# A change to a kernel

A Trainium2 kernel in Tile for eight cores. Each change is traced through the code before it is run; then its result is given, and at the end why.

## The inputs

From the reference program:

~~~python
kernel_name = 'mk_flamingo_gated_d1_seqx_r2_dc914b'
~~~

The reference program's inputs, by name, type and shape, before any split over the cores:

~~~text
x: bfloat16 [4, 2048, 512]
ctx_768: bfloat16 [4, 154, 384]
g_xattn: bfloat16 [1]
g_ffn: bfloat16 [1]
L0_xattn_Wq: bfloat16 [512, 1024]
L0_xattn_Wk: bfloat16 [384, 1024]
L0_xattn_Wv: bfloat16 [384, 1024]
L0_xattn_Wo: bfloat16 [1024, 512]
L0_xattn_bo: bfloat16 [512]
L0_ffn_router_w: bfloat16 [512, 8]
L0_ffn_w1: bfloat16 [8, 512, 2048]
L0_ffn_w2: bfloat16 [8, 2048, 512]
~~~

## The kernel

This version passes the check below.

~~~python
from contextlib import ExitStack
from concourse import mybir, bass
ALU = mybir.AluOpType
ACT = mybir.ActivationFunctionType
AX = mybir.AxisListType
ENG = mybir.EngineType
BF = mybir.dt.bfloat16
F32 = mybir.dt.float32
I32 = mybir.dt.int32
PSUM = bass.MemoryType.PSUM
NT = 8
D = 512
H = 16
KEYS = 154
REM = KEYS - 128
RW = 516
GROUPS = [list(range(8))]
REACH = 60.0
def input_shard_spec():
    eight = ("core_a", "core_b", "hbm")
    return {
        "x": (("core_a", "core_b"), "hbm", None),
        "ctx_768": (("core_a", "core_b"), None, None),
        "L0_ffn_w1": (eight, None, None),
        "L0_ffn_w2": (eight, None, None),
    }
def kernel(tc, ins, outs):
    with tc.manual_schedule():
        _body(tc, ins, outs)
def _body(tc, ins, outs):
    nc = tc.nc
    x = ins["x"][:].rearrange("b s d -> (b s) d")
    ctx = ins["ctx_768"][:].rearrange("b s d -> (b s) d")
    wq, wk, wv, wo = (ins["L0_xattn_W" + c][:] for c in "qkvo")
    bo = ins["L0_xattn_bo"][:]
    rw = ins["L0_ffn_router_w"][:]
    w1 = ins["L0_ffn_w1"][:].rearrange("e d f -> (e d) f")
    w2 = ins["L0_ffn_w2"][:].rearrange("e f d -> (e f) d")
    out = outs[0][:].rearrange("b s d -> (b s) d")
    ag = nc.dram_tensor("ag_rows", [NT * 8 * 128, RW], BF)
    agt = ag[:].rearrange("(t r p) d -> t p r d", t=NT, r=8)
    es = ExitStack()
    const = es.enter_context(tc.tile_pool(name="const", bufs=1))
    work = es.enter_context(tc.tile_pool(name="work", bufs=2))
    early_cm = tc.tile_pool(name="early", bufs=1)
    early = early_cm.__enter__()
    pick_in = const.tile([128, 8, NT], BF, name="pick_in")
    xt = early.tile([128, NT, D], BF, name="xt")
    ctx_s = early.tile([128, 2, 384], BF, name="ctx_s")
    wk_s = early.tile([128, 3, 1024], BF, name="wk_s")
    wq_s = early.tile([128, 4, 1024], BF, name="wq_s")
    wv_s = early.tile([128, 3, 1024], BF, name="wv_s")
    gx = early.tile([128, 2], BF, name="gx")
    bo_s = early.tile([128, D], BF, name="bo_s")
    rw_s = early.tile([128, 4, 8], BF, name="rw_s")
    wo_s = const.tile([128, 8, D], BF, name="wo_s")
    w1_s = const.tile([128, 4, 2048], BF, name="w1_s")
    w2_s = const.tile([128, 16, D], BF, name="w2_s")
    xv = x.rearrange("(t p) d -> p t d", p=128)
    wqv = wq.rearrange("(k p) n -> p k n", p=128)
    nc.scalar.preload_act_table_set("natural_log_exp_and_others")
    diff = early.tile([128, 128], BF, name="diff")
    nc.gpsimd.iota(diff[:], pattern=[[1, 128]], base=0, channel_multiplier=-1,
                   allow_small_or_imprecise_dtypes=True)
    nc.scalar.dma_start(out=ctx_s[0:REM, 1], in_=ctx[128:KEYS])
    nc.scalar.dma_start(out=ctx_s[:, 0], in_=ctx[0:128])
    nc.sync.dma_start(out=xt[:, 0:2], in_=xv[:, 0:2])
    nc.sync.dma_start(out=wk_s[:], in_=wk.rearrange("(k p) n -> p k n", p=128))
    nc.sync.dma_start(out=xt[:, 2:4], in_=xv[:, 2:4])
    nc.sync.dma_start(out=wq_s[:, :, 0:512], in_=wqv[:, :, 0:512])
    nc.sync.dma_start(out=wq_s[:, :, 512:1024], in_=wqv[:, :, 512:1024])
    nc.sync.dma_start(out=xt[:, 4:8], in_=xv[:, 4:8])
    nc.sync.dma_start(out=wv_s[:], in_=wv.rearrange("(k p) n -> p k n", p=128))
    nc.sync.dma_start(out=wo_s[:], in_=wo.rearrange("(k p) n -> p k n", p=128))
    nc.sync.dma_start(out=w1_s[:], in_=w1.rearrange("(k p) f -> p k f", p=128))
    nc.sync.dma_start(out=w2_s[:], in_=w2.rearrange("(k p) d -> p k d", p=128))
    eps = const.tile([128, 1], F32, name="eps")
    nc.gpsimd.memset(eps[:], 1e-5)
    ident = const.tile([128, 128], BF, name="ident")
    nc.vector.tensor_scalar(ident[:], diff[:], 0.0, None, ALU.is_equal)
    kr = const.tile([128, 8, 64], BF, name="kr")
    nc.gpsimd.memset(kr[:], 0.0)
    nc.gpsimd.dma_start(out=gx[:, 0:1], in_=ins["g_xattn"][:].rearrange("(o f) -> o f", o=1).to_broadcast([128, 1]))
    nc.gpsimd.dma_start(out=gx[:, 1:2], in_=ins["g_ffn"][:].rearrange("(o f) -> o f", o=1).to_broadcast([128, 1]))
    nc.gpsimd.dma_start(out=bo_s[:], in_=bo.rearrange("(o d) -> o d", o=1).to_broadcast([128, D]))
    nc.gpsimd.dma_start(out=rw_s[:], in_=rw.rearrange("(k p) e -> p k e", p=128))
    ones = const.tile([128, 128], BF, name="ones")
    nc.gpsimd.memset(ones[:], 1.0)
    vr = const.tile([128, 4, 4, 65], BF, name="vr")
    nc.gpsimd.memset(vr[:], 0.0)
    for j in range(4):
        nc.gpsimd.memset(vr[32 * j:32 * j + REM, :, j, 64:65], 1.0)
    vm = const.tile([128, H, 65], BF, name="vm")
    nc.gpsimd.memset(vm[:, :, 64:65], 1.0)
    halves = early.tile([128, 2], BF, name="halves")
    nc.gpsimd.memset(halves[:], 0.0)
    nc.gpsimd.memset(halves[0:64, 0:1], 1.0)
    nc.gpsimd.memset(halves[64:128, 1:2], 1.0)
    big = early.tile([128, 2], BF, name="big")
    nc.gpsimd.memset(big[:], 0.0)
    nmt = const.tile([128, NT * 128], BF, name="nmt")
    nc.gpsimd.memset(nmt[:], 0.0)
    bo_t = early.tile([128, D], F32, name="bo_t")
    ht = early.tile([128, 4, NT * 128], BF, name="ht")
    xb = const.tile([128, NT, D], F32, name="xb")
    qt = const.tile([128, 8, NT * 128], BF, name="qt")
    kt = const.tile([128, 8, KEYS], BF, name="kt")
    ctxt = early.tile([128, 3, KEYS], BF, name="ctxt")
    x1 = [const.tile([128, D], BF, name=f"x1_{t}") for t in range(NT)]
    auxb = const.tile([128, NT, 4], BF, name="auxb")
    pick = const.tile([128, NT], BF, name="pick")
    es1 = ExitStack()
    cc = es1.enter_context(tc.collective(replica_groups=GROUPS, shared_outs=[ag[:], pick_in[:]], sems=2))
    s_pick, s_row = cc.sems
    def rstd_of(mv, rstd, tag):
        n = mv.shape[1]
        ln = work.tile([128, n, 1], F32, name="ln", tag="ln" + tag)
        nc.scalar.activation(ln[:], mv[:, :, 1:2], ACT.Ln, bias=eps[:])
        nc.scalar.activation(rstd, ln[:], ACT.Exp, scale=-0.5)
    def moments(src, mv, tag):
        st = work.tile([128, 6], F32, name="st", tag="st" + tag, bufs=4)
        nc.vector.bn_stats(st[:], src)
        nc.vector.bn_aggr(mv, st[:])
    psa = ExitStack()
    ps1 = psa.enter_context(tc.tile_pool(name="ps_one", bufs=2, space=PSUM))
    pss = psa.enter_context(tc.tile_pool(name="ps_s", bufs=1, space=PSUM))
    pst = psa.enter_context(tc.tile_pool(name="ps_st", bufs=2, space=PSUM))
    mv1 = early.tile([128, NT, 2], F32, name="mv1")
    rs1 = early.tile([128, NT, 1], F32, name="rs1")
    hbs = {}
    def norm_stats(t0):
        for t in range(t0, t0 + 2):
            moments(xt[:, t], mv1[:, t], "a")
        rstd_of(mv1[:, t0:t0 + 2], rs1[:, t0:t0 + 2], "a")
    def norm_apply(t):
        hb = early.tile([128, D], BF, name="hb", bufs=4)
        nc.vector.tensor_scalar(hb[:], xt[:, t], mv1[:, t, 0:1], rs1[:, t], ALU.subtract, ALU.mult)
        hbs[t] = hb
    def norm_turn(t):
        tp = ps1.tile([128, 4, 128], BF, name="tp", tag="one")
        for k in range(4):
            nc.tensor.transpose(tp[:, k], hbs[t][:, k * 128:(k + 1) * 128], ident[:])
        nc.vector.tensor_copy(ht[:, :, t * 128:(t + 1) * 128], tp[:])
    def queries(ch, m, copy):
        qp = ps1.tile([128, D], F32, name="qp", tag="one")
        for k in range(4):
            nc.tensor.matmul(qp[:], lhsT=wq_s[:, k, m * 128:(m + 1) * 128],
                             rhs=ht[:, k, ch * 512:(ch + 1) * 512], start=(k == 0), stop=(k == 3))
        copy(qt[:, m, ch * 512:(ch + 1) * 512], qp[:])
    def keys(m0, n):
        kp = pst.tile([128, n, KEYS], F32, name="kp", tag="st")
        for m in range(m0, m0 + n):
            for k in range(3):
                nc.tensor.matmul(kp[:, m - m0], lhsT=wk_s[:, k, m * 128:(m + 1) * 128], rhs=ctxt[:, k],
                                 start=(k == 0), stop=(k == 2))
        nc.scalar.copy(kt[:, m0:m0 + n], kp[:])
        nc.gpsimd.tensor_copy(kr[0:64, m0:m0 + n, 0:REM], kt[0:64, m0:m0 + n, 128:KEYS])
        nc.gpsimd.tensor_copy(kr[64:128, m0:m0 + n, 32:32 + REM], kt[64:128, m0:m0 + n, 128:KEYS])
    def vals(c):
        vp = pst.tile([128, 2, D], F32, name="vp", tag="st")
        for k in range(3):
            nc.tensor.matmul(vp[:, 0], lhsT=ctxt[:, k, 0:128], rhs=wv_s[:, k, c * 512:(c + 1) * 512],
                             start=(k == 0), stop=(k == 2))
        for k in range(3):
            for j in range(4):
                nc.tensor.matmul(vp[32 * j:32 * j + REM, 1], lhsT=ctxt[:, k, 128:KEYS],
                                 rhs=wv_s[:, k, c * 512:(c + 1) * 512], start=(k == 0), stop=(k == 2),
                                 tile_position=(0, 32 * j))
        nc.scalar.copy(vm[:, 8 * c:8 * c + 8, 0:64], vp[:, 0].rearrange("p (h d) -> p h d", d=64))
        for j in range(4):
            nc.scalar.copy(
                vr[32 * j:32 * j + REM, 2 * c:2 * c + 2, j, 0:64],
                vp[32 * j:32 * j + REM, 1].rearrange("p (g j d) -> p g j d", g=2, j=4)[:, :, j])
    gram = pss.tile([128, 8, 64], F32, name="gram", tag="sp")
    gs = early.tile([128, 8, 64], BF, name="gs")
    ku = early.tile([128, 8, KEYS], BF, name="ku")
    def gram_of(m):
        for k in range(4):
            for b in range(2):
                w = wq_s[:, k, (2 * m + b) * 64:(2 * m + b + 1) * 64]
                nc.tensor.matmul(gram[64 * b:64 * b + 64, m], lhsT=w, rhs=w, start=(k == 0), stop=(k == 3))
    def gram_keys(m0, n):
        up = pst.tile([128, n, KEYS], F32, name="up", tag="st")
        for m in range(m0, m0 + n):
            for b in range(2):
                r = slice(64 * b, 64 * b + 64)
                nc.tensor.matmul(up[r, m - m0], lhsT=gs[r, m], rhs=kt[r, m], start=True, stop=True)
        nc.vector.tensor_tensor(ku[:, m0:m0 + n], up[:], kt[:, m0:m0 + n], ALU.mult)
    def lengths():
        sq = pst.tile([128, 2, 8, 2], F32, name="sq", tag="st")
        for m in range(8):
            nc.tensor.matmul(sq[:, 0, m], lhsT=ku[:, m, 0:128], rhs=halves[:], start=True, stop=True)
            nc.tensor.matmul(sq[0:REM, 1, m], lhsT=ku[:, m, 128:KEYS], rhs=halves[:], start=True, stop=True)
        nc.vector.tensor_reduce(big[:, 0:1], sq[:, 0].rearrange("p m b -> p (m b)"), AX.X, ALU.max)
        nc.vector.tensor_reduce(big[0:REM, 1:2], sq[0:REM, 1].rearrange("p m b -> p (m b)"), AX.X, ALU.max)
    wide = const.tile([1, 1], I32, name="wide")
    def compare():
        bt = pst.tile([1, 2, 128], BF, name="bt", tag="st")
        for i in range(2):
            nc.tensor.transpose(bt[:, i], big[:, i:i + 1], ident[:])
        top = early.tile([1, 1], F32, name="top")
        nc.vector.tensor_reduce(top[:], bt[:].rearrange("o i p -> o (i p)"), AX.X, ALU.max)
        nc.vector.tensor_single_scalar(wide[:], top[:], (REACH * 8.0) ** 2 / D, op=ALU.is_ge)
    norm_stats(0)
    for k in range(3):
        cp = ps1.tile([128, KEYS], BF, name="cp", tag="one")
        nc.tensor.transpose(cp[:, 0:128], ctx_s[:, 0, k * 128:(k + 1) * 128], ident[:])
        nc.tensor.transpose(cp[:, 128:KEYS], ctx_s[0:REM, 1, k * 128:(k + 1) * 128], ident[0:REM, 0:REM])
        nc.vector.tensor_copy(ctxt[:, k], cp[:])
    norm_apply(0)
    norm_apply(1)
    keys(0, 3)
    norm_turn(0)
    norm_turn(1)
    norm_stats(2)
    keys(3, 3)
    norm_apply(2)
    norm_apply(3)
    keys(6, 2)
    norm_turn(2)
    norm_turn(3)
    queries(0, 0, nc.scalar.copy)
    queries(0, 1, nc.scalar.copy)
    norm_stats(4)
    for m in range(4):
        gram_of(m)
    queries(0, 2, nc.scalar.copy)
    queries(0, 3, nc.scalar.copy)
    norm_apply(4)
    norm_apply(5)
    for m in range(4, 8):
        gram_of(m)
    nc.scalar.copy(gs[:], gram[:])
    queries(0, 4, nc.scalar.copy)
    norm_stats(6)
    queries(0, 5, nc.scalar.copy)
    gram_keys(0, 3)
    norm_turn(4)
    norm_apply(6)
    norm_apply(7)
    gram_keys(3, 3)
    queries(0, 6, nc.scalar.copy)
    gram_keys(6, 2)
    norm_turn(5)
    queries(0, 7, nc.scalar.copy)
    lengths()
    norm_turn(6)
    norm_turn(7)
    vals(0)
    compare()
    flag = nc.values_load(wide[:], engines=[ENG.PE, ENG.DVE], min_val=0, max_val=1)
    vals(1)
    sel_m = const.tile([128, 8, 128], BF, name="sel_m")
    nc.gpsimd.tensor_scalar(
        sel_m[0:64], ident[0:64, 0:16:2].unsqueeze(2).to_broadcast([64, 8, 128]), -1.0, None, ALU.mult)
    nc.gpsimd.tensor_scalar(
        sel_m[64:128], ident[64:128, 65:80:2].unsqueeze(2).to_broadcast([64, 8, 128]), -1.0, None, ALU.mult)
    sel_r = const.tile([128, 8, 2, 32], BF, name="sel_r")
    nc.gpsimd.memset(sel_r[:], 0.0)
    nc.gpsimd.tensor_scalar(
        sel_r[0:64, :, :, 0:REM],
        ident[0:64, 0:16].rearrange("p (a b) -> p a b", b=2).unsqueeze(3).to_broadcast([64, 8, 2, REM]),
        -1.0, None, ALU.mult)
    nm = const.tile([128, 128], BF, name="nm")
    def row_max(t):
        tsl = slice(t * 128, (t + 1) * 128)
        nc.vector.memset(nm[:], 0.0)
        for h0, n in ((0, 6), (6, 6), (12, 4)):
            sp = pst.tile([128, 2, 512], F32, name="sp", tag="st")
            for i in range(n):
                h = h0 + i
                b, j = i % 2, i // 2
                r = 64 * (h % 2)
                nc.tensor.matmul(sp[:, b, j * KEYS:(j + 1) * KEYS], lhsT=qt[r:r + 64, h // 2, tsl],
                                 rhs=kt[r:r + 64, h // 2], start=True, stop=True)
            nc.vector.tensor_reduce(
                nm[:, h0:h0 + n].rearrange("p (j b) -> p b j", b=2),
                sp[:, :, 0:(n // 2) * KEYS].rearrange("p b (j s) -> p b j s", s=KEYS),
                AX.X, ALU.max)
        nc.vector.tensor_copy(nm[:, 64:80], nm[:, 0:16])
        np_ = ps1.tile([128, 128], BF, name="np_", tag="one")
        nc.tensor.transpose(np_[:], nm[:], ident[:])
        nc.vector.tensor_copy(nmt[:, tsl], np_[:])
    def guard(ch):
        with tc.If(flag > 0):
            for t in range(4 * ch, 4 * ch + 4):
                row_max(t)
    pt = [[None] * 8, [None] * 8]
    pr = [[None] * 2, [None] * 2]
    pools = {}
    def probs(ch, j):
        csl = slice(ch * 512, (ch + 1) * 512)
        sp = pst.tile([128, 2, 512], F32, name="stp", tag="st")
        for b in range(2):
            r = 64 * b
            nc.tensor.matmul(sp[:, b], lhsT=kt[r:r + 64, j, 0:128], rhs=qt[r:r + 64, j, csl],
                             start=True, stop=False)
        for b in range(2):
            r = 64 * b
            nc.tensor.matmul(sp[:, b], lhsT=sel_m[r:r + 64, j], rhs=nmt[r:r + 64, csl],
                             start=False, stop=True)
        p = pools["att"].tile([128, 2, 512], BF, name="pt", bufs=16)
        nc.scalar.activation(p[:], sp[:], ACT.Exp, scale=0.125)
        pt[ch][j] = p
    def probs_rem(ch, gg):
        csl = slice(ch * 512, (ch + 1) * 512)
        sp = pst.tile([128, 2, 512], F32, name="srp", tag="st")
        for i in range(2):
            for b in range(2):
                pair = 2 * (2 * gg + i) + b
                nc.tensor.matmul(sp[64 * b:64 * b + 64, i], lhsT=kr[:, pair], rhs=qt[:, pair, csl],
                                 start=True, stop=False)
            for b in range(2):
                pair = 2 * (2 * gg + i) + b
                nc.tensor.matmul(sp[64 * b:64 * b + 64, i], lhsT=sel_r[:, pair].rearrange("p a b -> p (a b)"),
                                 rhs=nmt[:, csl], start=False, stop=True)
        p = pools["att"].tile([128, 2, 512], BF, name="pr", bufs=4)
        nc.scalar.activation(p[:], sp[:], ACT.Exp, scale=0.125)
        pr[ch][gg] = p
    o_sb, ots, x1ts, sts = {}, {}, {}, {}
    def values(t, pool, tag, g0):
        ch = t // 4
        lsl = slice((t % 4) * 128, (t % 4 + 1) * 128)
        if g0 == 0:
            o_sb[t] = pools["att"].tile([128, H, 64], BF, name="o_s", bufs=2)
        av = pool.tile([128, 2, 512], F32, name="av", tag=tag)
        for i in range(2):
            g = g0 + i
            nc.tensor.matmul(av[:, i, 0:260], lhsT=pr[ch][g // 2][:, g % 2, lsl],
                             rhs=vr[:, g].rearrange("p j d -> p (j d)"), start=True, stop=False,
                             skip_group_check=True)
            for jj in range(4):
                h = 4 * g + jj
                nc.tensor.matmul(av[:, i, jj * 65:(jj + 1) * 65], lhsT=pt[ch][h // 2][:, h % 2, lsl],
                                 rhs=vm[:, h], start=False, stop=(jj == 3), skip_group_check=True)
        avv = av[:, :, 0:260].rearrange("p i (j d) -> p i j d", d=65)
        rec = work.tile([128, 2, 4, 1], F32, name="rec")
        nc.vector.reciprocal(rec[:], avv[:, :, :, 64:65])
        nc.vector.tensor_tensor(
            o_sb[t][:, 4 * g0:4 * g0 + 8].rearrange("p (i j) d -> p i j d", i=2), avv[:, :, :, 0:64],
            rec[:].to_broadcast([128, 2, 4, 64]), ALU.mult)
    def turn(t, op_):
        for m in range(8):
            nc.tensor.transpose(op_[:, m], o_sb[t][:, 2 * m:2 * m + 2].rearrange("p h d -> p (h d)"), ident[:])
        ot = pools["att"].tile([128, 8, 128], BF, name="ot", bufs=2)
        nc.scalar.copy(ot[:], op_[:])
        ots[t] = ot
    def project(t):
        wp = ps1.tile([128, D], F32, name="wp", tag="one")
        for m in range(8):
            nc.tensor.matmul(wp[:], lhsT=ots[t][:, m], rhs=wo_s[:, m], start=(m == 0), stop=(m == 7))
        nc.vector.scalar_tensor_tensor(x1[t][:], wp[:], tg[:, 0:1], xb[:, t], ALU.mult, ALU.add)
        row_inc.append(cc.remote_dma_broadcast_einops(
            agt[t][:, :, 0:D], x1[t][:], remote_sem=s_row, repeat="R p f -> S p R f"))
        moments(x1[t][:], mv2[:, t], "b")
        if t % 2 == 1:
            rstd_of(mv2[:, t - 1:t + 1], aux[:, t - 1:t + 1, 2:3], "b")
    row_inc = []
    mv2 = const.tile([128, NT, 2], F32, name="mv2")
    aux = const.tile([128, NT, 4], F32, name="aux")
    lg = const.tile([128, NT, 8], F32, name="lg")
    nc.gpsimd.memset(auxb[:], 0.0)
    def turn_x1(t, xp):
        for k in range(4):
            nc.tensor.transpose(xp[:, k], x1[t][:, k * 128:(k + 1) * 128], ident[:])
        x1t = pools["att"].tile([128, 4, 128], BF, name="x1t", bufs=2)
        nc.scalar.copy(x1t[:], xp[:])
        x1ts[t] = x1t
    def route(t):
        lp = ps1.tile([128, 8], F32, name="lp", tag="one")
        for q in range(8):
            nc.tensor.matmul(lp[:], lhsT=x1ts[t][:, q % 4], rhs=rwh[:, q // 4, q % 4],
                             start=(q == 0), stop=(q == 7))
        nc.vector.tensor_scalar(lg[:, t], lp[:], aux[:, t, 2:3], None, ALU.mult)
    def choose(t0, n):
        ts = slice(t0, t0 + n)
        lm = work.tile([128, n, 1], F32, name="lm")
        nc.vector.tensor_reduce(lm[:], lg[:, ts], AX.X, ALU.max)
        ld = work.tile([128, n, 8], F32, name="ld")
        nc.vector.tensor_tensor(ld[:], lg[:, ts], lm[:].to_broadcast([128, n, 8]), ALU.subtract)
        eq = work.tile([128, n, 8], F32, name="eq")
        nc.vector.scalar_tensor_tensor(eq[:], ld[:], 0.0, erev[:, 0:n], ALU.is_ge, ALU.mult)
        nc.vector.tensor_reduce(pick[:, ts].unsqueeze(2), eq[:], AX.X, ALU.max)
        ex = work.tile([128, n, 8], F32, name="ex")
        nc.scalar.activation(ex[:], ld[:], ACT.Exp)
        inc = None
        if t0 + n == NT:
            nc.scalar.preload_act_table_set("gelu_apprx_tanh_and_others")
            inc = cc.remote_dma_broadcast_einops(
                pick_in[:], pick[:], remote_sem=s_pick, repeat="R p f -> S p R f")
        sm = work.tile([128, n, 1], F32, name="sm")
        nc.vector.tensor_reduce(sm[:], ex[:], AX.X, ALU.add)
        nc.vector.reciprocal(sm[:], sm[:])
        nc.vector.tensor_copy(auxb[:, ts, 1:2], mv2[:, ts, 0:1])
        nc.vector.tensor_copy(auxb[:, ts, 2:3], aux[:, ts, 2:3])
        nc.vector.tensor_scalar(auxb[:, ts, 0:1], sm[:], tg[:, 1:2], None, ALU.mult)
        for t in range(t0, t0 + n):
            row_inc.append(cc.remote_dma_broadcast_einops(
                agt[t][:, :, D:RW], auxb[:, t], remote_sem=s_row, repeat="R p f -> S p R f"))
        return inc
    guard(0)
    tg = const.tile([128, 2], F32, name="tg")
    att_cm = tc.tile_pool(name="att", bufs=2)
    pools["att"] = att_cm.__enter__()
    def small_consts():
        nc.vector.tensor_scalar(tg[:], gx[:], 30.0, None, ALU.min)
        nc.scalar.activation(tg[:], tg[:], ACT.Exp, scale=2.0)
        yield
        nc.vector.tensor_scalar(tg[:], tg[:], 1.0, None, ALU.add)
        nc.vector.reciprocal(tg[:], tg[:])
        nc.vector.tensor_scalar(tg[:], tg[:], -2.0, 1.0, ALU.mult, ALU.add)
        nc.vector.tensor_scalar(bo_t[:], bo_s[:], tg[:, 0:1], None, ALU.mult)
        for t in range(NT):
            nc.gpsimd.tensor_tensor(xb[:, t], xt[:, t], bo_t[:], ALU.add)
        yield
        rm = pss.tile([128, 8], F32, name="rm", tag="sp")
        for k in range(4):
            nc.tensor.matmul(rm[:], lhsT=ones[:], rhs=rw_s[:, k], start=(k == 0), stop=(k == 3))
        rmean = work.tile([128, 8], F32, name="rmean", bufs=1)
        nc.vector.tensor_scalar(rmean[:], rm[:], 1.0 / D, None, ALU.mult)
        rwc = work.tile([128, 4, 8], F32, name="rwc", bufs=1)
        nc.vector.tensor_tensor(rwc[:], rw_s[:], rmean[:].unsqueeze(1).to_broadcast([128, 4, 8]), ALU.subtract)
        nc.vector.tensor_copy(rwh[:, 0], rwc[:])
        nc.vector.tensor_tensor(rwh[:, 1], rwc[:], rwh[:, 0], ALU.subtract)
        yield
        nc.vector.tensor_scalar(uinc[:], diff[:], 0.0, None, ALU.is_ge)
        nc.vector.tensor_scalar(uexc[:], diff[:], 0.0, None, ALU.is_gt)
        yield
        nc.vector.tensor_scalar(sup[:], diff[:], 1.0, None, ALU.is_equal)
        nc.vector.tensor_tensor(step[:], ident[:], sup[:], ALU.subtract)
        yield
    rwh = const.tile([128, 2, 4, 8], BF, name="rwh")
    uinc = const.tile([128, 128], BF, name="uinc")
    uexc = const.tile([128, 128], BF, name="uexc")
    sup = const.tile([128, 128], BF, name="sup")
    step = const.tile([128, 128], BF, name="step")
    slot_f = const.tile([128, 1024], F32, name="slot_f")
    slot_b = const.tile([64, 256], BF, name="slot_b")
    slotp = const.tile([128, NT], F32, name="slotp")
    erev = const.tile([128, 4, 8], F32, name="erev")
    steps = small_consts()
    for j in range(0, 8, 2):
        queries(1, j, nc.vector.tensor_copy)
        queries(1, j + 1, nc.vector.tensor_copy)
        probs(0, j)
        next(steps, None)
        probs(0, j + 1)
        next(steps, None)
    nc.gpsimd.iota(slot_f[:], pattern=[[1, 1024]], base=0, channel_multiplier=0,
                   allow_small_or_imprecise_dtypes=True)
    nc.gpsimd.iota(slot_b[:], pattern=[[1, 256]], base=0, channel_multiplier=0,
                   allow_small_or_imprecise_dtypes=True)
    nc.gpsimd.iota(slotp[:], pattern=[[128, NT]], base=0, channel_multiplier=1,
                   allow_small_or_imprecise_dtypes=True)
    nc.gpsimd.iota(erev[:], pattern=[[0, 4], [-1, 8]], base=8, channel_multiplier=0,
                   allow_small_or_imprecise_dtypes=True)
    wcol = const.tile([128, 2], BF, name="wcol")
    ci = const.tile([128, 4], I32, name="ci")
    nc.gpsimd.iota(ci[:, 0:1], pattern=[[0, 1]], base=0, channel_multiplier=1)
    nc.vector.tensor_single_scalar(ci[:, 1:2], ci[:, 0:1], 63, op=ALU.bitwise_and)
    nc.vector.tensor_single_scalar(ci[:, 2:3], ci[:, 1:2], 3, op=ALU.arith_shift_right)
    nc.vector.tensor_single_scalar(ci[:, 3:4], ci[:, 0:1], 7, op=ALU.bitwise_and)
    cf = const.tile([128, 4], F32, name="cf")
    nc.vector.tensor_copy(cf[:], ci[:])
    nc.vector.tensor_copy(wcol[:, 0:1], cf[:, 1:2])
    nc.vector.tensor_scalar(wcol[:, 1:2], cf[:, 3:4], 8.0, cf[:, 2:3], ALU.mult, ALU.add)
    dw = pss.tile([128, 2], F32, name="dw", tag="sp")
    nc.tensor.matmul(dw[:], lhsT=step[:], rhs=wcol[:], start=True, stop=True)
    nc.vector.tensor_copy(wcol[:], dw[:])
    pid = nc.vector.partition_id()
    mine = const.tile([128, 1], F32, name="mine")
    nc.vector.tensor_copy(mine[:], erev[:, 0, bass.ds(pid, 1)])
    is_mine = const.tile([128, 8], F32, name="is_mine")
    nc.vector.tensor_scalar(is_mine[:], erev[:, 0], mine[:], None, ALU.is_equal)
    is_prior = const.tile([128, 8], F32, name="is_prior")
    nc.vector.tensor_scalar(is_prior[:], erev[:, 0], mine[:], None, ALU.is_gt)
    probs_rem(0, 0)
    guard(1)
    probs_rem(0, 1)
    def one(name, shape, dtype):
        return ps1.tile(shape, dtype, name=name, tag="one")
    for t in range(4):
        values(t, pss, "sp", 0)
        probs(1, 2 * t)
        probs(1, 2 * t + 1)
        if t >= 3:
            route(t - 3)
        values(t, pss, "sp", 2)
        if t >= 1:
            project(t - 1)
        turn(t, one("op_", [128, 8, 128], BF))
        if t >= 2:
            turn_x1(t - 2, one("xp", [128, 4, 128], BF))
    probs_rem(1, 0)
    probs_rem(1, 1)
    for t in range(4, NT):
        if t == 4:
            project(3)
        values(t, pst, "st", 0)
        values(t, pst, "st", 2)
        route(t - 3)
        if t > 4:
            project(t - 1)
        if t == 6:
            choose(0, 4)
        ox = pss.tile([128, 2, 512], F32, name="ox", tag="sp")
        turn(t, ox[:, 0].bitcast(BF).rearrange("p (m n) -> p m n", m=8))
        turn_x1(t - 2, ox[:, 1].bitcast(BF)[:, 0:512].rearrange("p (m n) -> p m n", m=4))
    ox = pst.tile([128, 2, 512], F32, name="ox2", tag="st")
    turn_x1(6, ox[:, 1].bitcast(BF)[:, 0:512].rearrange("p (m n) -> p m n", m=4))
    route(5)
    choose(4, 2)
    project(7)
    route(6)
    turn_x1(7, ox[:, 0].bitcast(BF)[:, 0:512].rearrange("p (m n) -> p m n", m=4))
    route(7)
    p_inc = choose(6, 2)
    psa.close()
    att_cm.__exit__(None, None, None)
    early_cm.__exit__(None, None, None)
    late = es.enter_context(tc.tile_pool(name="late", bufs=2))
    psf = es.enter_context(tc.tile_pool(name="ps_f", bufs=1, space=PSUM))
    def find(mk, cols, n, tag, slots, res):
        tot = psf.tile([cols, 1], F32, name="tot", tag="g", bufs=2)
        nc.tensor.matmul(tot[:], lhsT=mk, rhs=ones[:, 0:1], start=True, stop=True)
        tots = late.tile([cols, 1], BF, name="tots" + tag, bufs=1)
        nc.vector.tensor_copy(tots[:], tot[:])
        dmk = late.tile([128, cols], BF, name="dmk" + tag, bufs=1)
        nc.vector.tensor_tensor(dmk[:, 1:cols], mk[:, 1:cols], mk[:, 0:cols - 1], ALU.subtract)
        nc.vector.tensor_copy(dmk[:, 0:1], mk[:, 0:1])
        yield
        cps = psf.tile([cols, 2], F32, name="cps", tag="g", bufs=2)
        nc.tensor.matmul(cps[:, 0:1], lhsT=uexc[0:cols, 0:cols], rhs=tots[:], start=True, stop=True)
        nc.tensor.matmul(cps[:, 1:2], lhsT=sup[0:cols, 0:cols], rhs=tots[:], start=True, stop=True)
        wps = psf.tile([cols, 128], F32, name="wps", tag="g", bufs=2)
        nc.tensor.matmul(wps[:], lhsT=dmk[:], rhs=uinc[:], start=True, stop=True)
        col = late.tile([cols, 1], F32, name="col" + tag, bufs=1)
        nc.vector.tensor_copy(col[:], cps[:, 0:1])
        wsb = late.tile([cols, 131], BF, name="wsb" + tag, bufs=1)
        nc.vector.tensor_copy(wsb[:, 128:129], cps[:, 1:2])
        nc.vector.tensor_copy(wsb[:, 0:128], wps[:])
        nc.vector.tensor_copy(wsb[:, 129:131], wcol[0:cols])
        past = late.tile([cols, n * 128], BF, name="past" + tag, bufs=1)
        nc.vector.tensor_scalar(past[:], slots, col[:], None, ALU.is_ge)
        cnt = late.tile([128, n], F32, name="cnt" + tag, bufs=1)
        gidx = late.tile([128, n], I32, name="gidx" + tag, bufs=1)
        tidx = late.tile([128, n], I32, name="tidx" + tag, bufs=1)
        for a in range(0, n, 2):
            yield
            gps = psf.tile([128, 2, 256], F32, name="gps", tag="g", bufs=2)
            for u in range(2):
                nc.tensor.matmul(gps[:, u, 0:131], lhsT=past[:, (a + u) * 128:(a + u + 1) * 128], rhs=wsb[:],
                                 start=True, stop=True)
            sl = late.tile([128, 2, 1], F32, name="sl", bufs=2)
            nc.vector.tensor_tensor(sl[:], slotp[:, a:a + 2].unsqueeze(2), gps[:, :, 128:129], ALU.subtract)
            for u in range(2):
                junk = late.tile([128, 128], BF, name="junk")
                nc.vector.tensor_scalar(junk[:], gps[:, u, 0:128], sl[:, u], None, ALU.is_le, ALU.add,
                                        accum_out=cnt[:, a + u:a + u + 1])
            nc.vector.scalar_tensor_tensor(gidx[:, a:a + 2], gps[:, :, 130:131].rearrange("p a o -> p (a o)"),
                                           128.0, cnt[:, a:a + 2], ALU.mult, ALU.add)
            if tag == "b":
                nc.vector.scalar_tensor_tensor(
                    tidx[:, a:a + 2], gps[:, :, 129:130].rearrange("p a o -> p (a o)"),
                    128.0, cnt[:, a:a + 2], ALU.mult, ALU.add)
        res += [gidx, tidx]
    def fetch(rows, idx):
        nc.gpsimd.indirect_dma_start(
            out=rows, out_offset=None, in_=ag[:], in_offset=bass.IndirectOffsetOnAxis(ap=idx, axis=0))
    def place(rows, idx):
        ins_ = nc.gpsimd.indirect_dma_start(
            out=out, out_offset=bass.IndirectOffsetOnAxis(ap=idx, axis=0), in_=rows, in_offset=None)
        tc.declare_no_dep(ins_.ins, group="scatter", reason="tokens are distinct")
        tc.add_to_no_dep_group("scatter", ins_.ins)
    cc.wait_inc(s_pick, p_inc, acquire=[pick_in[:]])
    pk = pick_in[:].rearrange("p r t -> p (r t)")
    mk = late.tile([128, 128], BF, name="mk", bufs=1)
    nc.vector.tensor_scalar(mk[:, 0:64], pk, mine[:], None, ALU.is_equal)
    first_two = []
    for _ in find(mk[:, 0:64], 64, 2, "a", slot_b[:], first_two):
        pass
    xg = [late.tile([128, RW], BF, name=f"xg{a}", bufs=1) for a in range(NT)]
    res = [late.tile([128, RW], BF, name=f"res{a}", bufs=1) for a in range(2)]
    cc.wait_inc(s_row, sum(row_inc), acquire=[ag[:]])
    for a in range(2):
        fetch(xg[a][:], first_two[0][:, a:a + 1])
    es1.close()
    ridx = late.tile([128, 8, NT], I32, name="ridx", bufs=1)
    yall = [late.tile([128, 8, D], BF, name=f"yall{a}", bufs=1) for a in range(NT)]
    cc = es.enter_context(tc.collective(
        replica_groups=GROUPS, shared_outs=[ridx[:]] + [t[:] for t in yall], sems=9))
    s_idx, s_y = cc.sems[0], cc.sems[1:9]
    kept = late.tile([128, NT], F32, name="kept", bufs=1)
    i_inc = []
    def fill():
        ohx = late.tile([128, 64, 8], BF, name="ohx", bufs=1)
        nc.vector.tensor_tensor(ohx[:], pk.unsqueeze(2).to_broadcast([128, 64, 8]),
                                erev[:, 0].unsqueeze(1).to_broadcast([128, 64, 8]), ALU.is_equal)
        tot = psf.tile([64, 8], F32, name="tot", tag="g", bufs=2)
        for e in range(8):
            nc.tensor.matmul(tot[:, e:e + 1], lhsT=ohx[:, :, e], rhs=ones[:, 0:1], start=True, stop=True)
        tots = late.tile([64, 8], BF, name="tots", bufs=1)
        nc.vector.tensor_copy(tots[:], tot[:])
        before = late.tile([64, 64, 8], BF, name="before", bufs=1)
        nc.vector.tensor_tensor(before[:], uexc[0:64, 0:64].unsqueeze(2).to_broadcast([64, 64, 8]),
                                tots[:].unsqueeze(1).to_broadcast([64, 64, 8]), ALU.mult)
        yield
        num = psf.tile([128, 8], F32, name="num", tag="g", bufs=2)
        nc.tensor.matmul(num[:], lhsT=ones[0:64], rhs=tots[:], start=True, stop=True)
        free = late.tile([128, 8], F32, name="free", bufs=1)
        nc.vector.tensor_scalar(free[:], num[:], -1.0, 1024.0, ALU.mult, ALU.add)
        junk9 = late.tile([128, 8], F32, name="junk9")
        first = late.tile([128, 1], F32, name="first", bufs=1)
        nc.vector.scalar_tensor_tensor(junk9[:], free[:], 0.0, is_prior[:], ALU.max, ALU.mult, accum_out=first[:])
        last = late.tile([128, 1], F32, name="last", bufs=1)
        junk7 = late.tile([128, 8], F32, name="junk7")
        nc.vector.scalar_tensor_tensor(junk7[:], free[:], 0.0, is_mine[:], ALU.max, ALU.mult, accum_out=last[:])
        nc.vector.tensor_tensor(last[:], last[:], first[:], ALU.add)
        pos = psf.tile([128, 512], F32, name="pos", tag="g", bufs=2)
        nc.tensor.matmul(pos[:], lhsT=uinc[:], rhs=ohx[:].rearrange("p c e -> p (c e)"), start=True, stop=False)
        nc.tensor.matmul(pos[:], lhsT=ones[0:64], rhs=before[:].rearrange("p c e -> p (c e)"),
                         start=False, stop=True)
        over = late.tile([128, 64, 8], BF, name="over", bufs=1)
        nc.vector.scalar_tensor_tensor(over[:], pos[:].rearrange("p (c e) -> p c e", e=8), 1024.5, ohx[:],
                                       ALU.is_ge, ALU.mult)
        dm = late.tile([128, 64], BF, name="dm", bufs=1)
        nc.vector.tensor_reduce(dm[:], over[:], AX.X, ALU.max)
        yield
        dt = psf.tile([64, 1], F32, name="dt", tag="g", bufs=2)
        nc.tensor.matmul(dt[:], lhsT=dm[:], rhs=ones[:, 0:1], start=True, stop=True)
        dts = late.tile([64, 1], F32, name="dts", bufs=1)
        nc.vector.tensor_copy(dts[:], dt[:])
        db = late.tile([64, 64], BF, name="db", bufs=1)
        nc.vector.tensor_scalar(db[:], uexc[0:64, 0:64], dts[:], None, ALU.mult)
        yield
        rank = psf.tile([128, 64], F32, name="rank", tag="g", bufs=2)
        nc.tensor.matmul(rank[:], lhsT=uinc[:], rhs=dm[:], start=True, stop=False)
        nc.tensor.matmul(rank[:], lhsT=ones[0:64], rhs=db[:], start=False, stop=True)
        after = late.tile([128, 64], BF, name="after", bufs=1)
        nc.vector.scalar_tensor_tensor(after[:], rank[:], first[:], dm[:], ALU.is_gt, ALU.mult)
        nc.vector.scalar_tensor_tensor(mk[:, 64:128], rank[:], last[:], after[:], ALU.is_le, ALU.mult)
        junk8 = late.tile([128, 8], F32, name="junk8")
        n_mine = late.tile([128, 1], F32, name="n_mine", bufs=1)
        nc.vector.scalar_tensor_tensor(junk8[:], num[:], 0.0, is_mine[:], ALU.add, ALU.mult, accum_out=n_mine[:])
        nc.vector.tensor_scalar(kept[:], slotp[:], n_mine[:], None, ALU.is_lt)
        every = []
        yield from find(mk[:], 128, NT, "b", slot_f[:], every)
        gidx, tidx = every
        i_inc.append(cc.remote_dma_broadcast_einops(
            ridx[:], tidx[:], remote_sem=s_idx, repeat="R p f -> S p R f"))
        fetch(res[0][:], gidx[:, 0:1])
        fetch(xg[2][:], gidx[:, 2:3])
        fetch(res[1][:], gidx[:, 1:2])
        for a in range(3, NT):
            fetch(xg[a][:], gidx[:, a:a + 1])
    prepared = {}
    def prepare(a):
        aux = late.tile([128, 4], F32, name="auxg", bufs=3)
        nc.vector.tensor_copy(aux[:], xg[a][:, D:RW])
        hb = late.tile([128, D], BF, name="hb2")
        nc.vector.tensor_scalar(hb[:], xg[a][:, 0:D], aux[:, 1:2], aux[:, 2:3], ALU.subtract, ALU.mult)
        prepared[a] = (aux, hb)
    def turn_h(a):
        aux, hb = prepared[a]
        tp = psf.tile([128, 4, 128], BF, name="tp2", tag="t", bufs=1)
        for k in range(4):
            nc.tensor.transpose(tp[:, k], hb[:, k * 128:(k + 1) * 128], ident[:])
        h2 = late.tile([128, 4, 128], BF, name="h2")
        nc.vector.tensor_copy(h2[:], tp[:])
        prepared[a] = (aux, h2)
    y_inc, yps = {}, {}
    def send(a):
        aux, _ = prepared[a]
        nc.vector.tensor_tensor(aux[:, 0:1], aux[:, 0:1], kept[:, a:a + 1], ALU.mult)
        yo = late.tile([128, D], BF, name="yo", bufs=3)
        nc.vector.scalar_tensor_tensor(yo[:], yps[a][:], aux[:, 0:1], (res[a] if a < 2 else xg[a])[:, 0:D],
                                       ALU.mult, ALU.add)
        y_inc[a] = cc.remote_dma_broadcast_einops(
            yall[a][:], yo[:], remote_sem=s_y[a], repeat="R p f -> S p R f")
    def scatter(a, r0, r1):
        if r0 == 0:
            cc.wait_inc(s_y[a], y_inc[a], acquire=[yall[a][:]])
        for r in range(r0, r1):
            place(yall[a][:, r], ridx[:, r, a:a + 1])
    filling = fill()
    next(filling)
    prepare(0)
    turn_h(0)
    next(filling)
    prepare(1)
    for a in range(NT):
        _, h2 = prepared[a]
        gl = late.tile([128, 16, 128], BF, name="gl")
        for f4 in range(4):
            hp = psf.tile([128, 4, 128], F32, name="hp", tag="h", bufs=3)
            for f in range(4):
                for k in range(4):
                    nc.tensor.matmul(hp[:, f], lhsT=w1_s[:, k, (4 * f4 + f) * 128:(4 * f4 + f + 1) * 128],
                                     rhs=h2[:, k], start=(k == 0), stop=(k == 3))
            nc.scalar.activation(gl[:, 4 * f4:4 * f4 + 4], hp[:], ACT.Gelu_apprx_tanh)
            if a == 0 or (a == 1 and f4 < 3):
                next(filling, None)
            if f4 == 1 and a + 1 < NT and a != 1:
                if a > 1:
                    prepare(a + 1)
                turn_h(a + 1)
        yp = psf.tile([128, D], F32, name="yp", tag="y", bufs=2)
        for f in range(16):
            nc.tensor.matmul(yp[:], lhsT=gl[:, f], rhs=w2_s[:, f], start=(f == 0), stop=(f == 15))
            if f in (3, 7, 11) and a == 0:
                next(filling, None)
            if f == 10 and a == 1:
                prepare(2)
                turn_h(2)
        yps[a] = yp
        if a == 1:
            send(0)
            cc.wait_inc(s_idx, i_inc[0], acquire=[ridx[:]])
            send(1)
            scatter(0, 0, 8)
        elif a > 1:
            if a > 2:
                scatter(a - 2, 4, 8)
            send(a)
            scatter(a - 1, 0, 4)
    scatter(NT - 2, 4, 8)
    scatter(NT - 1, 0, 8)
    es.close()
~~~

## The check

Each version is built for the chip and then run in the instruction-level simulator with its race detector on. The run must end, and the outputs must be finite and agree with the reference within bounds. A version can fail by a data race, a semaphore race, a deadlock, NaN or inf, wrong values, a read of memory that it has not written, or a refusal by the build. The simulator fills memory that was never written with NaN and refuses most reads of bytes that still belong to an earlier tile. Tile gives a tile its slot at its first write; tiles of one tag take their slots in the order in which the code first writes them, while other ready work may be reordered; a deadlock over slots is found when the kernel is built.

## Change 1, to the kernel above

~~~diff
--- before.py
+++ after.py
@@ -62,9 +62,9 @@
     diff = early.tile([128, 128], BF, name="diff")
     nc.gpsimd.iota(diff[:], pattern=[[1, 128]], base=0, channel_multiplier=-1,
                    allow_small_or_imprecise_dtypes=True)
-    nc.scalar.dma_start(out=ctx_s[0:REM, 1], in_=ctx[128:KEYS])
-    nc.scalar.dma_start(out=ctx_s[:, 0], in_=ctx[0:128])
-    nc.sync.dma_start(out=xt[:, 0:2], in_=xv[:, 0:2])
+    nc.sync.dma_start(out=ctx_s[:, 0], in_=ctx[0:128])
+    nc.scalar.dma_start(out=xt[:, 0:2], in_=xv[:, 0:2])
+    nc.sync.dma_start(out=ctx_s[0:REM, 1], in_=ctx[128:KEYS])
     nc.sync.dma_start(out=wk_s[:], in_=wk.rearrange("(k p) n -> p k n", p=128))
     nc.sync.dma_start(out=xt[:, 2:4], in_=xv[:, 2:4])
     nc.sync.dma_start(out=wq_s[:, :, 0:512], in_=wqv[:, :, 0:512])
@@ -123,7 +123,7 @@
         nc.vector.bn_aggr(mv, st[:])
     psa = ExitStack()
     ps1 = psa.enter_context(tc.tile_pool(name="ps_one", bufs=2, space=PSUM))
-    pss = psa.enter_context(tc.tile_pool(name="ps_s", bufs=1, space=PSUM))
+    pss = psa.enter_context(tc.tile_pool(name="ps_s", bufs=2, space=PSUM))
     pst = psa.enter_context(tc.tile_pool(name="ps_st", bufs=2, space=PSUM))
     mv1 = early.tile([128, NT, 2], F32, name="mv1")
     rs1 = early.tile([128, NT, 1], F32, name="rs1")
@@ -250,6 +250,20 @@
     compare()
     flag = nc.values_load(wide[:], engines=[ENG.PE, ENG.DVE], min_val=0, max_val=1)
     vals(1)
+    slot_f = const.tile([128, 1024], F32, name="slot_f")
+    slot_b = const.tile([64, 256], BF, name="slot_b")
+    slotp = const.tile([128, NT], F32, name="slotp")
+    erev = const.tile([128, 4, 8], F32, name="erev")
+    nc.gpsimd.iota(slot_f[:], pattern=[[1, 1024]], base=0, channel_multiplier=0,
+                   allow_small_or_imprecise_dtypes=True)
+    nc.gpsimd.iota(slot_b[:], pattern=[[1, 256]], base=0, channel_multiplier=0,
+                   allow_small_or_imprecise_dtypes=True)
+    nc.gpsimd.iota(slotp[:], pattern=[[128, NT]], base=0, channel_multiplier=1,
+                   allow_small_or_imprecise_dtypes=True)
+    nc.gpsimd.iota(erev[:], pattern=[[0, 4], [-1, 8]], base=8, channel_multiplier=0,
+                   allow_small_or_imprecise_dtypes=True)
+    ci = const.tile([128, 4], I32, name="ci")
+    nc.gpsimd.iota(ci[:, 0:1], pattern=[[0, 1]], base=0, channel_multiplier=1)
     sel_m = const.tile([128, 8, 128], BF, name="sel_m")
     nc.gpsimd.tensor_scalar(
         sel_m[0:64], ident[0:64, 0:16:2].unsqueeze(2).to_broadcast([64, 8, 128]), -1.0, None, ALU.mult)
@@ -318,13 +332,13 @@
         nc.scalar.activation(p[:], sp[:], ACT.Exp, scale=0.125)
         pr[ch][gg] = p
     o_sb, ots, x1ts, sts = {}, {}, {}, {}
-    def values(t, pool, tag, g0):
+    def values(t, pool, tag, g0, n):
         ch = t // 4
         lsl = slice((t % 4) * 128, (t % 4 + 1) * 128)
         if g0 == 0:
             o_sb[t] = pools["att"].tile([128, H, 64], BF, name="o_s", bufs=2)
-        av = pool.tile([128, 2, 512], F32, name="av", tag=tag)
-        for i in range(2):
+        av = pool.tile([128, n, 512], F32, name="av", tag=tag)
+        for i in range(n):
             g = g0 + i
             nc.tensor.matmul(av[:, i, 0:260], lhsT=pr[ch][g // 2][:, g % 2, lsl],
                              rhs=vr[:, g].rearrange("p j d -> p (j d)"), start=True, stop=False,
@@ -334,11 +348,11 @@
                 nc.tensor.matmul(av[:, i, jj * 65:(jj + 1) * 65], lhsT=pt[ch][h // 2][:, h % 2, lsl],
                                  rhs=vm[:, h], start=False, stop=(jj == 3), skip_group_check=True)
         avv = av[:, :, 0:260].rearrange("p i (j d) -> p i j d", d=65)
-        rec = work.tile([128, 2, 4, 1], F32, name="rec")
+        rec = work.tile([128, n, 4, 1], F32, name="rec")
         nc.vector.reciprocal(rec[:], avv[:, :, :, 64:65])
         nc.vector.tensor_tensor(
-            o_sb[t][:, 4 * g0:4 * g0 + 8].rearrange("p (i j) d -> p i j d", i=2), avv[:, :, :, 0:64],
-            rec[:].to_broadcast([128, 2, 4, 64]), ALU.mult)
+            o_sb[t][:, 4 * g0:4 * g0 + 4 * n].rearrange("p (i j) d -> p i j d", i=n), avv[:, :, :, 0:64],
+            rec[:].to_broadcast([128, n, 4, 64]), ALU.mult)
     def turn(t, op_):
         for m in range(8):
             nc.tensor.transpose(op_[:, m], o_sb[t][:, 2 * m:2 * m + 2].rearrange("p h d -> p (h d)"), ident[:])
@@ -352,9 +366,10 @@
         nc.vector.scalar_tensor_tensor(x1[t][:], wp[:], tg[:, 0:1], xb[:, t], ALU.mult, ALU.add)
         row_inc.append(cc.remote_dma_broadcast_einops(
             agt[t][:, :, 0:D], x1[t][:], remote_sem=s_row, repeat="R p f -> S p R f"))
-        moments(x1[t][:], mv2[:, t], "b")
-        if t % 2 == 1:
-            rstd_of(mv2[:, t - 1:t + 1], aux[:, t - 1:t + 1, 2:3], "b")
+    def spread(t0, n):
+        for t in range(t0, t0 + n):
+            moments(x1[t][:], mv2[:, t], "b")
+        rstd_of(mv2[:, t0:t0 + n], aux[:, t0:t0 + n, 2:3], "b")
     row_inc = []
     mv2 = const.tile([128, NT, 2], F32, name="mv2")
     aux = const.tile([128, NT, 4], F32, name="aux")
@@ -429,15 +444,20 @@
         nc.vector.tensor_scalar(sup[:], diff[:], 1.0, None, ALU.is_equal)
         nc.vector.tensor_tensor(step[:], ident[:], sup[:], ALU.subtract)
         yield
+        nc.vector.tensor_single_scalar(ci[:, 1:2], ci[:, 0:1], 63, op=ALU.bitwise_and)
+        nc.vector.tensor_single_scalar(ci[:, 2:3], ci[:, 1:2], 3, op=ALU.arith_shift_right)
+        nc.vector.tensor_single_scalar(ci[:, 3:4], ci[:, 0:1], 7, op=ALU.bitwise_and)
+        cf = const.tile([128, 4], F32, name="cf")
+        nc.vector.tensor_copy(cf[:], ci[:])
+        nc.vector.tensor_copy(wcol[:, 0:1], cf[:, 1:2])
+        nc.vector.tensor_scalar(wcol[:, 1:2], cf[:, 3:4], 8.0, cf[:, 2:3], ALU.mult, ALU.add)
+        yield
     rwh = const.tile([128, 2, 4, 8], BF, name="rwh")
     uinc = const.tile([128, 128], BF, name="uinc")
     uexc = const.tile([128, 128], BF, name="uexc")
     sup = const.tile([128, 128], BF, name="sup")
     step = const.tile([128, 128], BF, name="step")
-    slot_f = const.tile([128, 1024], F32, name="slot_f")
-    slot_b = const.tile([64, 256], BF, name="slot_b")
-    slotp = const.tile([128, NT], F32, name="slotp")
-    erev = const.tile([128, 4, 8], F32, name="erev")
+    wcol = const.tile([128, 2], BF, name="wcol")
     steps = small_consts()
     for j in range(0, 8, 2):
         queries(1, j, nc.vector.tensor_copy)
@@ -446,27 +466,6 @@
         next(steps, None)
         probs(0, j + 1)
         next(steps, None)
-    nc.gpsimd.iota(slot_f[:], pattern=[[1, 1024]], base=0, channel_multiplier=0,
-                   allow_small_or_imprecise_dtypes=True)
-    nc.gpsimd.iota(slot_b[:], pattern=[[1, 256]], base=0, channel_multiplier=0,
-                   allow_small_or_imprecise_dtypes=True)
-    nc.gpsimd.iota(slotp[:], pattern=[[128, NT]], base=0, channel_multiplier=1,
-                   allow_small_or_imprecise_dtypes=True)
-    nc.gpsimd.iota(erev[:], pattern=[[0, 4], [-1, 8]], base=8, channel_multiplier=0,
-                   allow_small_or_imprecise_dtypes=True)
-    wcol = const.tile([128, 2], BF, name="wcol")
-    ci = const.tile([128, 4], I32, name="ci")
-    nc.gpsimd.iota(ci[:, 0:1], pattern=[[0, 1]], base=0, channel_multiplier=1)
-    nc.vector.tensor_single_scalar(ci[:, 1:2], ci[:, 0:1], 63, op=ALU.bitwise_and)
-    nc.vector.tensor_single_scalar(ci[:, 2:3], ci[:, 1:2], 3, op=ALU.arith_shift_right)
-    nc.vector.tensor_single_scalar(ci[:, 3:4], ci[:, 0:1], 7, op=ALU.bitwise_and)
-    cf = const.tile([128, 4], F32, name="cf")
-    nc.vector.tensor_copy(cf[:], ci[:])
-    nc.vector.tensor_copy(wcol[:, 0:1], cf[:, 1:2])
-    nc.vector.tensor_scalar(wcol[:, 1:2], cf[:, 3:4], 8.0, cf[:, 2:3], ALU.mult, ALU.add)
-    dw = pss.tile([128, 2], F32, name="dw", tag="sp")
-    nc.tensor.matmul(dw[:], lhsT=step[:], rhs=wcol[:], start=True, stop=True)
-    nc.vector.tensor_copy(wcol[:], dw[:])
     pid = nc.vector.partition_id()
     mine = const.tile([128, 1], F32, name="mine")
     nc.vector.tensor_copy(mine[:], erev[:, 0, bass.ds(pid, 1)])
@@ -479,40 +478,52 @@
     probs_rem(0, 1)
     def one(name, shape, dtype):
         return ps1.tile(shape, dtype, name=name, tag="one")
+    def side(name, shape, dtype):
+        return pss.tile(shape, dtype, name=name, tag="sp")
+    dw = pss.tile([128, 2], F32, name="dw", tag="sp")
+    nc.tensor.matmul(dw[:], lhsT=step[:], rhs=wcol[:], start=True, stop=True)
+    nc.vector.tensor_copy(wcol[:], dw[:])
     for t in range(4):
-        values(t, pss, "sp", 0)
+        values(t, pss, "sp", 0, 1)
         probs(1, 2 * t)
+        values(t, pss, "sp", 1, 1)
         probs(1, 2 * t + 1)
+        values(t, pss, "sp", 2, 1)
         if t >= 3:
             route(t - 3)
-        values(t, pss, "sp", 2)
+        values(t, pss, "sp", 3, 1)
         if t >= 1:
             project(t - 1)
         turn(t, one("op_", [128, 8, 128], BF))
         if t >= 2:
             turn_x1(t - 2, one("xp", [128, 4, 128], BF))
+        if t == 2:
+            spread(0, 2)
     probs_rem(1, 0)
     probs_rem(1, 1)
     for t in range(4, NT):
         if t == 4:
             project(3)
-        values(t, pst, "st", 0)
-        values(t, pst, "st", 2)
+        values(t, pst, "st", 0, 2)
+        values(t, pst, "st", 2, 2)
         route(t - 3)
         if t > 4:
             project(t - 1)
+        turn(t, side("op_", [128, 8, 128], BF))
+        turn_x1(t - 2, side("xp", [128, 4, 128], BF))
+        if t == 4:
+            spread(2, 2)
         if t == 6:
+            spread(4, 2)
+        if t == 7:
             choose(0, 4)
-        ox = pss.tile([128, 2, 512], F32, name="ox", tag="sp")
-        turn(t, ox[:, 0].bitcast(BF).rearrange("p (m n) -> p m n", m=8))
-        turn_x1(t - 2, ox[:, 1].bitcast(BF)[:, 0:512].rearrange("p (m n) -> p m n", m=4))
-    ox = pst.tile([128, 2, 512], F32, name="ox2", tag="st")
-    turn_x1(6, ox[:, 1].bitcast(BF)[:, 0:512].rearrange("p (m n) -> p m n", m=4))
+    turn_x1(6, side("xp", [128, 4, 128], BF))
     route(5)
+    project(7)
+    turn_x1(7, side("xp", [128, 4, 128], BF))
+    spread(6, 2)
+    route(6)
     choose(4, 2)
-    project(7)
-    route(6)
-    turn_x1(7, ox[:, 0].bitcast(BF)[:, 0:512].rearrange("p (m n) -> p m n", m=4))
     route(7)
     p_inc = choose(6, 2)
     psa.close()
~~~

### Trace

1. The hunks in order.
- Loads: `ctx_s[:, 0]` and `ctx_s[0:REM, 1]` move to the sync queue, `xt[:, 0:2]` to the scalar queue.
- `pss` goes from `bufs=1` to `bufs=2`.
- `slot_f`, `slot_b`, `slotp`, `erev`, `ci` and their iotas move up, before `sel_m`.
- `values` gains `n`, which shapes `av`, `rec` and the `o_sb` slice.
- Moments and rstd leave `project` for `spread(t0, n)`.
- `small_consts` gains a sixth segment (`ci` arithmetic, `cf`, `wcol`); `wcol` is declared before `steps`.
- The old block goes, and `dw` moves after `probs_rem(0, 1)`.
- The `t` loops use one-bank `values` calls and `side` tiles; `choose` and `spread` are placed anew.

2. Loads. Do the three regions keep a single writer each? `ctx_s[:, 0]`, `ctx_s[0:REM, 1]` and `xt[:, 0:2]` are disjoint from the other loads. The transposes read `ctx_s[0:REM, 1, ...]`, only the 26 loaded rows. Tile builds the waits from tile accesses, so the issuing queue does not matter. SP and ACT both may issue plain DMAs. Closed.

3. PSUM space. `ps_one` holds 2 × one bank: `qp` and `wp` are 512 × 4 = 2048 B, `op_` is 8 × 128 × 2 = 2048 B. `ps_st` has `[128, 2, 512]` F32 = 4096 B, two banks, times 2 = 4. For `ps_s` under tag `sp`: `gram` 8 × 64 × 4 = 2048 B, `rm` 32 B, `dw` 8 B, `av` with `n = 1` 2048 B, `op_` 2048 B, `xp` 1024 B. The largest is one bank, times 2 = 2. Total 2 + 2 + 4 = 8 banks, exactly what the Trainium skill's PSUM page gives. Does any `sp` tile still need two banks? The calls with `n = 2` are `values(t, pst, "st", 0, 2)` and `values(t, pst, "st", 2, 2)`, both in `pst`. The old two-bank `ox` tiles are gone. It fits with none spare.

4. Moved iotas. Who writes `erev` before `mine` reads it? The gpsimd iota, now earlier under the same name. `ci[:, 0:1]` is written by iota; segment six writes column 1 from 0, column 2 from 1, column 3 from 0, so `tensor_copy(cf[:], ci[:])` reads four written columns. Integer bit operations stay on the vector engine as in the removed lines. `ci` is bound in `_body` before the generator runs, and `wcol` is bound before `steps = small_consts()`. SBUF tiles are the same in number and shape, and `rec` only has smaller variants of an unchanged maximum.

5. Does segment six run at all? The generator yields after `tg`, `xb`, `rwh`, `uinc/uexc`, `sup/step`, `wcol`. The loop over `j = 0, 2, 4, 6` makes two `next` calls each, eight in all. The sixth call, at `j = 4`, runs the new segment; the seventh ends the generator and the eighth returns None. `dw` then reads `step` (fifth) and both columns of `wcol` (sixth). The later `tensor_copy(wcol[:], dw[:])` overwrites `wcol` after the matmul that produces its source. Nothing between reads the overwritten form; `find` comes much later.

6. `values` by hand. For `t = 0, g0 = 1, n = 1`: `g = 1`, `pr[0][0][:, 1, 0:128]`, heads 4 to 7, `pt[0][2]` and `pt[0][3]`, output `o_sb[0][:, 4:8]` split with `i=1`, `j=4`. For `g0 = 3`: `pr[0][1][:, 1]`, heads 12 to 15, output 12:16. Four calls fill 0:16; `g0 == 0` alone allocates `o_sb[t]`. For `t >= 4`, `n = 2` gives 0:8 and 8:16. Both operands of the final multiply have shape `[128, n, 4, 64]`. Only `avv` is in PSUM, since `rec` is in SBUF, so one PSUM input per vector instruction holds.

7. Accumulation bits. Each `av[:, i]` lies in its own bank. The first matmul with `start=True` covers columns 0:260, and the per-head matmuls add over 65 columns each. A start clears its own bank only, so a second `av` in the other `sp` slot leaves the first intact. Closed.

8. Could the `sp` rotation deadlock? Each user is complete before the next tile's first write in trace order: `gram` ends at `nc.scalar.copy(gs[:], gram[:])`, `rm` within its segment, `dw` at its copy, each `av` at its multiply, each `op_` and `xp` at its scalar copy. At the tail the sequence is `op_`(7), `xp`(5), `xp`(6), `xp`(7); each waits for a copy already traced. No cycle forms.

9. Attention rings. `ot` has two buffers: `turn(t)` needs `ots[t-2]` free, read by `project(t-2)` at trip `t-1`. For `turn(5)`, `project(3)` ran at the head of trip 4. `x1t` has two buffers: `turn_x1(5)` at trip 7 needs `x1ts[3]`, read by `route(3)` at trip 6. `turn_x1(6)` needs `route(4)`, trip 7. `turn_x1(7)` needs `route(5)`, two calls before it. `pt` takes 8 + 8 of 16 slots.

10. Is `aux[:, t, 2:3]` written before `route(t)`? `spread(0, 2)` closes trip 2, after `project(0)` and `project(1)`; `route(0)` is trip 3, `route(1)` trip 4. `spread(2, 2)` ends trip 4, `x1[3]` having come from `project(3)` at its head; `route(2)` is trip 5, `route(3)` trip 6. `spread(4, 2)` at trip 6 follows `project(5)`; `route(4)` is trip 7, `route(5)` the tail. `project(7)` then `spread(6, 2)` precede `route(6)` and `route(7)`. All eight are covered.

11. `choose`. `choose(0, 4)` at trip 7 reads `lg` 0 to 3, last written at trip 6. `choose(4, 2)` follows `route(5)`, and `choose(6, 2)` follows `route(7)`. Only the last has `t0 + n == NT`, so `p_inc` is set once with every `pick` column written. `mv2` and `aux` for its tokens exist. The gelu preload comes after all Ln and Exp calls, since `spread(6, 2)` precedes it. `row_inc` still collects 8 row and 8 auxiliary broadcasts, so the summed wait keeps its count.

12. Bank conflicts: two live `sp` tiles sit in different banks, and same-tile writer and reader are tied by data dependences. The riskiest new access is `route(6)` reading `aux[:, 6, 2:3]`; `spread(6, 2)`, just before it, closes that. The exact eight-bank total also holds. The forecast is a pass, with residual risk in builder behaviour outside the printed lines.

Verdict before the run: it passes the check (chance of passing: 91 in 100).

### Result

The version passed the check.

## Why change 1 passed

A near version read memory that it had not written, or went out of bounds:

~~~text
concourse.bass_interp.WorkerFailure: Worker process crashed during simulation: 1 (exit code 1), 2 (exit code 1), 3 (exit code 1), 4 (exit code 1), 5 (exit code 1), 6 (exit code 1), 7 (exit code 1), 8 (exit code 1)
Worker 1 raised RuntimeError: Attempt to read data for sbuf tensor aux_573 (id: 79) accessed memory that's uninitialized
(The other workers' errors are in this exception's `raised`, and on stderr.)
~~~

From that version to this one:

~~~diff
--- before.py
+++ after.py
@@ -521,8 +521,8 @@
     route(5)
     project(7)
-    choose(4, 2)
-    route(6)
     turn_x1(7, side("xp", [128, 4, 128], BF))
     spread(6, 2)
+    route(6)
+    choose(4, 2)
     route(7)
     p_inc = choose(6, 2)
~~~

The rule comes from the message and the check: the simulator refuses most reads of unwritten bytes, the read of `aux` in the near version among them. Change 1 takes the statistics out of `project`, which used to run `rstd_of(...)` on odd `t`, and puts them in `spread(t0, n)`. `route(t)` multiplies by `aux[:, t, 2:3]`, and `spread` is now the only writer of that column.

The tail is the tightest place. `project(7)` supplies `x1[7]`, `spread(6, 2)` writes tokens 6 and 7, and only then do `route(6)` and `route(7)` read. The earlier pairs hold as well: `spread(0, 2)` in trip 2 precedes `route(0)` in trip 3, `spread(2, 2)` in trip 4 precedes `route(2)` in trip 5, and `spread(4, 2)` in trip 6 precedes `route(4)` in trip 7.

The near version placed `route(6)` before `spread(6, 2)`, so no earlier line had written `aux[:, 6, 2:3]`. Its run stopped on `aux_573` as uninitialized. The message names the tensor but not the reader; the code gives it, since `aux` is read only in `route` and `choose`, and `route(6)` is the only such read placed before the write of its column. `choose(4, 2)`, also moved, reads tokens 4 and 5 only, which `spread(4, 2)` had written. In the kernel before the change, `project(7)` ran `rstd_of` for 6 and 7 before `route(6)`.

The trace in hindsight. The forecast was right. Step 10 decided it by pairing every `spread` with the `route` calls that read its tokens, and step 12 named `route(6)` reading `aux[:, 6, 2:3]` as the riskiest access, the read that the near version placed before its write. The recounts agree: 2 + 2 + 4 PSUM banks, eight `next` calls with the sixth running the new segment, and 8 + 8 broadcasts in `row_inc`. The pass settles the open doubts about the exact eight-bank total and a slot deadlock in the `sp` rotation, as far as build and simulator go; a chip run is not run.

To carry over. When per-token statistics move out of a producer into a batched helper, pair each helper call with every later reader of its columns, especially in the unrolled tail where calls are ordered by hand.
